# A change to a kernel

A Trainium2 kernel in raw Bass. Each change is traced through the code before it is run; then its result is given, and at the end why.

## The inputs

From the reference program:

~~~python
kernel_name = 'mk_xattn_ffn_d1_seqx_r8_6e47cb'
~~~

The reference program's inputs, by name, type and shape:

~~~text
x: float32 [4, 256, 128]
ctx_1024: float32 [4, 512, 128]
L0_xattn_cos: float32 [512, 32]
L0_xattn_sin: float32 [512, 32]
L0_xattn_ln_lat_g: float32 [128]
L0_xattn_ln_lat_b: float32 [128]
L0_xattn_ln_ctx_g: float32 [128]
L0_xattn_ln_ctx_b: float32 [128]
L0_xattn_Wq: float32 [128, 1024]
L0_xattn_Wkv: float32 [128, 2048]
L0_xattn_Wo: float32 [1024, 128]
L0_xattn_bo: float32 [128]
L0_ffn_gamma1: float32 [128]
L0_ffn_Wq: float32 [128, 128]
L0_ffn_bq: float32 [128]
L0_ffn_Wdown: float32 [128, 64]
L0_ffn_bdown: float32 [64]
L0_ffn_Wup: float32 [64, 256]
L0_ffn_bup: float32 [256]
L0_ffn_Wo: float32 [128, 128]
L0_ffn_bo: float32 [128]
L0_ffn_gamma2: float32 [128]
L0_ffn_Wg: float32 [128, 8]
L0_ffn_bg: float32 [8]
L0_ffn_We: float32 [8, 128, 128]
~~~

## The kernel

This version passes the check below. Parts that the changes do not touch are left out, as marked.

~~~python
import concourse.bass as bass
from concourse import mybir
from contextlib import ExitStack
fp32 = mybir.dt.float32
fp32r = mybir.dt.float32r
ALU = mybir.AluOpType
ACT = mybir.ActivationFunctionType
AX = mybir.AxisListType.X
NB = 4
NT = 256
NS = 512
D = 128
H = 16
DH = 64
HALF = DH // 2
INNER = H * DH
PAIRS = H // 2
NPAIR = NB * PAIRS
TT = NT // 128
SC = NS // 128
LN_EPS = 1e-5
RMS_EPS = 1e-6
SCALE = DH ** -0.5
EXP_LOW = 1.6701700790245659e-05
EXP_HIGH = 59874.141715197818
G = 16
GD = D // G
L = 64
NE = 8
SCALE2 = GD ** -0.5
KV_AHEAD = 2
LAST_SLOT = NPAIR + 2 * PAIRS + 1
POST_STEPS = {
# ... lines 34 to 38 left out
LATE_STEPS = {
# ... lines 40 to 42 left out
OWN_STEPS = {
# ... lines 44 to 50 left out
    "sum_1b": [(6, "early"), (6, "end"), (6, "mid")],
    "exp_0": [(5, "end"), (6, "end"), (5, "c")],
    "exp_1": [(6, "c"), (7, "c"), (5, "c")],
    "weigh_0a": [(6, "mid"), (7, "first"), (6, "late")],
    "weigh_0b": [(7, "mid"), (8, "late"), (6, "end")],
    "weigh_sum_1": [(7, "end"), (8, "early"), (8, "early")],
    "reduce_0": [(7, "mid"), (9, "first"), (7, "early")],
    "reduce_1": [(8, "early"), (10, "mid"), (8, "mid")],
    "root_norm": [(10, "first"), (12, "late"), (9, "early")],
    "gate_exps": [(11, None), (12, None), (16, None)],
    "gates": [(11, "late"), (14, "end"), (11, "late")],
    "add_bias": [(1, -1), (0, 1), (0, -1)],
    "two_norms": [(2, 0), (2, 0), (1, 0)],
    "xl_bias": [(4, -1), (3, -1), (2, 0)],
    "products_1a": [(4, 0), (4, 1), (4, 0)],
    "products_1b": [(5, -1), (5, -1), (4, 1)],
    "weigh_1a": [(6, -1), (6, 0), (5, 1)],
    "weigh_1b": [(6, -1), (8, 0), (6, 1)],
    "mean_square": [(9, 1), (10, -1), (6, 1)],
    "sum_experts_0": [(13, 1), (15, -1), (13, -1)],
    "sum_experts_1": [(16, -1), (15, -1), (13, 1)],
}
PREP_STEPS = {(4, "c"): "ctx_T", (6, "a"): "lat_T"}
WARM_UP = {"cos_T": 11, "ctx_T": 0, "sin_T": 4, "lat_T": 4}
FIRST_STEPS = [("cos_T", 0), ("ctx_T", 0), ("sin_T", 0), ("lat_T", 0)]
def stands(step, b, slot, place):
    return OWN_STEPS[step][max(0, b - (NB - 3))] == (slot - PAIRS * (b + 1), place)
def side_step(slot, pos):
    for b in range(NB):
        at = (slot - PAIRS * (b + 1), pos)
        name = POST_STEPS.get(at)
        if b == NB - 2 and (at[0] >= 8 or name in LATE_STEPS.values()):
            name = LATE_STEPS.get(at)
        if name:
            return name, b
        name = PREP_STEPS.get((slot - PAIRS * (b - 1), pos)) if b else None
        if name:
            return name, b
    return None
OTHER_BANKS = {
# ... lines 91 to 97 left out
SIDE_BANKS = 6
def side_order():
    steps = list(FIRST_STEPS)
    for slot in range(-KV_AHEAD, LAST_SLOT):
        for pos in "abc":
            if side_step(slot, pos):
                steps.append(side_step(slot, pos))
    order, used = {}, [0] * SIDE_BANKS
    for step in steps:
        k = OTHER_BANKS.get(step, 0)
        order[step] = (k, used[k])
        used[k] += 1
    return order
SIDE = side_order()
def value_units(slot):
    b, p = divmod(slot, PAIRS)
    if p >= PAIRS - 2 and b + 1 < NB:
        first = 8 * (b + 1) + 2 * (p - (PAIRS - 2))
        return [first, first + 1]
    if 1 <= p <= 4 and 0 <= b < NB:
        return [8 * b + 3 + p]
    return []
def value_units_before(slot):
    return sum(len(value_units(s)) for s in range(-KV_AHEAD, slot))
def xattn_ffn(nc, x, ctx, cos, sin, ln_lat_g, ln_lat_b, ln_ctx_g, ln_ctx_b, Wq, Wkv, Wo, bo,
              gamma1, f_Wq, f_bq, f_Wdown, f_bdown, f_Wup, f_bup, f_Wo, f_bo, gamma2, f_Wg, f_bg, f_We, out):
    es = ExitStack()
    with es:
        def sb(name, shape, dt=fp32):
            return es.enter_context(nc.sbuf_tensor(name, shape, dt))
        def pb(name):
            return es.enter_context(nc.psum_tensor(name, [128, 512], fp32))
        def sem(name):
            return es.enter_context(nc.semaphore(name))
# ... lines 132 to 162 left out
        fwe = sb("fwe", [128, NE, D])
        c_stat = sb("c_stat", [128, SC, 6])
        c_mv = sb("c_mv", [128, SC, 2])
        c_rstd = sb("c_rstd", [128, SC])
        ctx_n = sb("ctx_n", [128, SC, D])
        l_stat = sb("l_stat", [128, TT, 6])
        l_mv = sb("l_mv", [128, TT, 2])
        l_rstd = sb("l_rstd", [128, TT])
        lat_2 = sb("lat_2", [128, TT, D])
        ctxT_f = sb("ctxT_f", [128, NS])
        latT_f = sb("latT_f", [128, NT])
        ctxT = sb("ctxT", [128, 2, NS], fp32r)
        latT = sb("latT", [128, 2, NT], fp32r)
        kcos = sb("kcos", [128, 2, NS])
        ksin = sb("ksin", [128, 2, NS])
        krot = sb("krot", [128, 2, NS])
        ks = sb("ks", [128, 3, 2, NS], fp32r)
        qs = sb("qs", [128, 2, 2, 2, NT], fp32r)
        v = sb("v", [128, SC, INNER])
        e = sb("e", [128, 4, SC, NT])
        esum = sb("esum", [128, 4, 2, NT])
        u = sb("u", [128, PAIRS, NT])
        spread_f = u[:, :, 0:128]
        on = sb("on", [128, PAIRS, NT])
        moe = on[:, :, :].rearrange("p g n -> p (g n)").rearrange("p (t e d) -> p t e d", t=TT, e=NE)
        rec = sb("rec", [128, NT])
        recS = sb("recS", [128, 2, NT], fp32r)
        f_stat = sb("f_stat", [128, TT, 6])
        f_mv = sb("f_mv", [128, TT, 2])
        f_rstd = sb("f_rstd", [128, TT])
        xl = sb("xl", [128, 2, TT, D])
        rr1 = sb("rr1", [128, TT])
        ss2 = sb("ss2", [128, TT])
# ... lines 196 to 243 left out
        s_kmul = sem("s_kmul")
        s_krot = sem("s_krot")
        s_khi = sem("s_khi")
        s_klo = sem("s_klo")
        s_qproj = sem("s_qproj")
        s_qhi = sem("s_qhi")
        s_qlo = sem("s_qlo")
        s_vproj = sem("s_vproj")
        s_v = sem("s_v")
        s_score = sem("s_score")
        s_exp = sem("s_exp")
        s_clip = sem("s_clip")
        s_esum = sem("s_esum")
        s_pv = sem("s_pv")
        s_sum = sem("s_sum")
        s_u = sem("s_u")
        s_rec = sem("s_rec")
        s_recS = sem("s_recS")
        s_xb = sem("s_xb")
        s_fstat = sem("s_fstat")
        s_rr1 = sem("s_rr1")
        s_frstd = sem("s_frstd")
        s_xl = sem("s_xl")
        s_hn = sem("s_hn")
        s_xlb = sem("s_xlb")
# ... lines 269 to 288 left out
        def f(ap):
            return ap.bitcast(fp32)
        block = es.enter_context(nc.Block())
        def made(name, b):
            k, n = SIDE[name, b]
            return s_side[k], n + 1
        def taken(name, b):
            k, n = SIDE[name, b]
            return s_side_free[k], n + 1
        def value_bank(n):
            return first_value_banks[n] if n < len(first_value_banks) else pj_k[n % 2]
        @block.sync
        def _(sp):
# ... lines 302 to 304 left out
            def load_ctx(b):
                if b >= 2:
                    sp.wait_ge(s_ctxn, b - 1)
                sp.dma_start(ctx_in[:, b % 2, :, :], ctx_v[:, SC * b:SC * b + SC, :]).then_inc(ld_ctx[b], 16)
            def load_vec(columns):
                for i in columns:
                    col = (ln_ctx_g, ln_ctx_b, ln_lat_g, ln_lat_b, gamma1, gamma2)[i]
                    sp.dma_start(vec[:, i:i + 1], col.rearrange("(p a) -> p a", a=1)).then_inc(ld_vec[i], 16)
# ... lines 313 to 338 left out
        def _(pe):
            def split3(out_ap, w_hi, w_lo, m_hi, m_lo):
                nc.tensor.matmul(out_ap, w_hi, m_hi, start=True, stop=False)
                nc.tensor.matmul(out_ap, w_hi, m_lo, start=False, stop=False)
                return nc.tensor.matmul(out_ap, w_lo, m_hi, start=False, stop=True)
# ... lines 344 to 359 left out
            def queries(j):
                b, p = divmod(j, PAIRS)
                if p == 0:
                    pe.wait_ge(s_latT, b + 1)
                if j == 0:
                    pe.wait_ge(s_wq, 1)
                if j:
                    pe.wait_ge(s_qlo, j)
                for h in range(2):
                    w = wqD[:, :, 2 * p + h, :, :].rearrange("k s t d -> k s (t d)")
                    last = split3(pj_q[:, h * NT:(h + 1) * NT], w[:, 0, :], w[:, 1, :], latT[:, 0, :], latT[:, 1, :])
                last.then_inc(s_qproj, 1)
            def values(n, slot):
                b, unit = divmod(n, 8)
                half, c = divmod(unit, SC)
                if n == 0:
                    pe.wait_ge(s_wv, 1)
                if n >= len(first_value_banks):
                    pe.wait_ge(s_v, n - 1)
                    pe.wait_ge(s_kmul, 2 * min(slot + KV_AHEAD + 1, NPAIR))
                rows = slice(128 * c, 128 * c + 128)
                cols = slice(512 * half, 512 * half + 512)
                split3(value_bank(n)[:, :], ctxT[:, 0, rows], ctxT[:, 1, rows], wvS[:, 0, cols], wvS[:, 1, cols])\
                    .then_inc(s_vproj, 1)
            def scores(j, h):
                if h == 0:
                    pe.wait_ge(s_klo, 2 * j + 2)
                    pe.wait_ge(s_qlo, j + 1)
                for half in range(2):
                    n = 4 * j + 2 * h + half
                    if n < 2:
                        pe.wait_ge(s_v, n + 1)
                    if n >= 2:
                        pe.wait_ge(s_exp, n - 1)
                    for c in range(2):
                        dst = sc_bank[n % 2][:, c * NT:(c + 1) * NT]
                        w = ks[:, j % 3, h, 128 * (2 * half + c):128 * (2 * half + c) + 128]
                        nc.tensor.matmul(dst, w, qs[:, j % 2, 0, h, :], start=True, stop=False)
                        last = nc.tensor.matmul(dst, w, qs[:, j % 2, 1, h, :], start=False, stop=True)
                    last.then_inc(s_score, 1)
            def times_values(j):
                b, p = divmod(j, PAIRS)
                pe.wait_ge(s_clip, 2 * j + 2)
                pe.wait_ge(s_v, 8 * b + (4 if p < PAIRS // 2 else 8))
                if j:
                    pe.wait_ge(s_u, j)
                for c in range(SC):
                    for h in range(2):
                        col = 128 * p + DH * h
                        last = nc.tensor.matmul(pv_bank[DH * h:DH * h + DH, 0:NT], v[:, c, col:col + DH],
                                                e[:, (2 * j + h) % 4, c, :], start=(c == 0), stop=(c == SC - 1))
                last.then_inc(s_pv, 1)
            def sums(j):
                b, p = divmod(j, PAIRS)
                if j < NPAIR - 1:
                    pe.wait_ge(s_esum, 2 * j + 2)
                    source, chunks = esum, 2
                else:
                    pe.wait_ge(s_clip, 2 * j + 2)
                    source, chunks = e, SC
                if p == 1 and b:
                    pe.wait_ge(s_rec, b)
                if j == 1:
                    pe.wait_ge(s_const, 2)
                    pe.wait_ge(s_v, 4)
                w = sum_rows[:, 24 - 8 * (p // 2):56 - 8 * (p // 2)]
                for c in range(chunks):
                    for g in range(4):
                        last = nc.tensor.matmul(sum_bank[32 * g:32 * g + 32, 0:NT], w,
                                                source[:, (2 * (j - 1) + g) % 4, c, :],
                                                start=(p == 1 and c == 0), stop=(p == PAIRS - 1 and c == chunks - 1))
                last.then_inc(s_sum, 1)
            def transposes(side, tiles):
                for t, tile in enumerate(tiles):
                    last = nc.tensor.transpose(side[:, 128 * t:128 * t + 128], tile, ident[:, :])
                return last
            def side_product(name, b):
                k, n = SIDE[name, b]
                side = side_banks[k]
                source = {"query_down": "h_T", "out_proj2": "o_T",
                          "gate": "h2_T"}.get(name)
                if source:
                    pe.wait_ge(*taken(source, b))
                if n:
                    pe.wait_ge(s_side_free[k], n)
                if (name, b) in FIRST_STEPS:
                    pass
                elif 1 <= k <= 2:
                    pe.wait_ge(s_exp, 4 * NPAIR)
                elif k == 3:
                    pe.wait_ge(s_qlo, NPAIR)
                elif k >= 4:
                    pe.wait_ge(s_kmul, 2 * NPAIR)
                    pe.wait_ge(s_v, 8 * NB)
                if name == "ctx_T":
                    pe.wait_ge(s_ctxn, b + 1)
                    last = transposes(side, [ctx_n[:, c, :] for c in range(SC)])
                elif name in ("cos_T", "sin_T"):
                    which = int(name == "sin_T")
# ... lines 459 to 517 left out
            def side_at(slot, pos):
                step = side_step(slot, pos)
                if step:
                    side_product(*step)
# ... lines 522 to 545 left out
        def _(act):
            def own(ins):
                own.n += 1
                ins.then_inc(own_act, 1)
                act.wait_ge(own_act, own.n)
# ... lines 551 to 554 left out
            def key_hi(j):
                act.wait_ge(s_krot, j + 1)
                if j >= 3:
                    act.wait_ge(s_score, 4 * (j - 3) + 4)
                for h in range(2):
                    rows = slice(DH * h, DH * h + DH)
                    nc.scalar.activation(ks[rows, j % 3, h, :], krot[rows, j % 2, :], ACT.Copy).then_inc(s_khi, 1)
            def query_hi(j):
                act.wait_ge(s_qproj, j + 1)
                if j >= 2:
                    act.wait_ge(s_score, 4 * (j - 2) + 4)
                nc.scalar.activation(qs[:, j % 2, 0, :, :].rearrange("p h n -> p (h n)"), pj_q[:, :], ACT.Copy)\
                    .then_inc(s_qhi, 1)
            def value_copy(n):
                b, unit = divmod(n, 8)
                half, c = divmod(unit, SC)
                act.wait_ge(s_vproj, n + 1)
                if b:
                    act.wait_ge(s_pv, PAIRS * (b - 1) + (PAIRS // 2 if half == 0 else PAIRS))
                nc.scalar.activation(v[:, c, 512 * half:512 * half + 512], value_bank(n)[:, :], ACT.Copy).then_inc(s_v, 1)
            def exps(j, h):
                for half in range(2):
                    n = 4 * j + 2 * h + half
                    act.wait_ge(s_score, n + 1)
                    if j >= 2 and h == 0 and half == 0:
                        act.wait_ge(s_pv, j - 1)
                        act.wait_ge(s_esum, 2 * (j - 1))
                    nc.scalar.activation(e[:, (2 * j + h) % 4, 2 * half:2 * half + 2, :].rearrange("p c n -> p (c n)"),
                                         sc_bank[n % 2][:, :], ACT.Exp, scale=SCALE).then_inc(s_exp, 1)
            def attention_copy(j):
                act.wait_ge(s_pv, j + 1)
                if j >= PAIRS:
                    act.wait_ge(*taken(f"norm{j % PAIRS // 2}", j // PAIRS - 1))
                nc.scalar.activation(u[:, j % PAIRS, :], pv_bank[:, 0:NT], ACT.Copy).then_inc(s_u, 1)
            def side_taken(slot, pos):
                step = side_step(slot, pos)
                if step:
                    take(*step)
            def take(name, b):
                k = SIDE[name, b][0]
                side, free = side_banks[k], s_side_free[k]
                if name == "ctx_T":
                    act.wait_ge(*made(name, b))
                    if b == 0:
                        act.wait_ge(ld_vec[0], 16)
                        act.wait_ge(ld_vec[1], 16)
                    else:
                        act.wait_ge(s_ctxT, b)
                    nc.scalar.activation(ctxT_f[:, :], side[:, :], ACT.Identity, scale=CTX_G, bias=CTX_B)\
                        .then_inc(free, 1)
                elif name in ("cos_T", "sin_T"):
                    act.wait_ge(*made(name, b))
                    dst = cosT if name == "cos_T" else sinT
                    nc.scalar.activation(dst[:, :], side[:, :], ACT.Copy).then_inc(free, 1)
                elif name == "lat_T":
# ... lines 610 to 636 left out
                elif name.startswith("moe") and b < NB - 1:
# ... lines 638 to 643 left out
                    for i in range(4):
                        last = nc.scalar.activation(moe[:, t, 4 * half + i, :], side[:, D * i:D * i + D], ACT.Copy,
                                                    scale=gate[:, t, 4 * half + i:4 * half + i + 1])
                        last.then_inc(free if i == 3 else s_moe, 1)
            act.wait_ge(ld["wk"], 16)
            nc.scalar.activation(wkA[:, 0, :], wk_in, ACT.Copy).then_inc(s_wkhi, 1)
# ... lines 650 to 659 left out
            def second_layer(slot, place):
                for b in range(NB):
                    for t in range(TT):
                        if not stands(f"exp_{t}", b, slot, place):
                            continue
                        act.wait_ge(s_attm, TT * b + t + 1)
                        a = att[:, t, :, :].rearrange("p h g -> p (h g)")
                        nc.scalar.activation(a, a, ACT.Exp, scale=SCALE2).then_inc(s_atte, 1)
            def gate_exps(slot):
                for b in range(NB):
                    if stands("gate_exps", b, slot, None):
                        act.wait_ge(s_glm, b + 1)
                        a = gl[:, :, :].rearrange("p t n -> p (t n)")
                        nc.scalar.activation(a, a, ACT.Exp).then_inc(s_gle, 1)
# ... lines 674 to 692 left out
        def products(engine, t, hh):
            q_v = q2[:, t, :].rearrange("p (h d) -> p h d", h=G)[:, 8 * hh:8 * hh + 8, :]
            k_v = kv2[:, t, :].rearrange("p (g c) -> p g c", g=G)[:, :, 0:GD]
            return engine.tensor_tensor(
                prod[:, t, 1024 * hh:1024 * hh + 1024].rearrange("p (h g d) -> p h g d", h=G // 2, g=G),
                q_v.unsqueeze(2).to_broadcast([128, G // 2, G, GD]),
                k_v.unsqueeze(1).to_broadcast([128, G // 2, G, GD]), ALU.mult)
        def weighted_values(engine, t, hh):
            v_v = kv2[:, t, :].rearrange("p (g c) -> p c g", g=G)[:, GD:2 * GD, :]
            return engine.tensor_tensor(
                prod[:, t, 1024 * hh:1024 * hh + 1024].rearrange("p (h d g) -> p h d g", h=G // 2, d=GD),
                att[:, t, 8 * hh:8 * hh + 8, :].unsqueeze(2).to_broadcast([128, G // 2, GD, G]),
                v_v.unsqueeze(1).to_broadcast([128, G // 2, GD, G]), ALU.mult)
        @block.vector
        def _(dve):
            def own(ins):
                own.n += 1
                ins.then_inc(own_dve, 1)
                dve.wait_ge(own_dve, own.n)
            own.n = 0
            def split_lo(dst, whole, hi):
                return nc.vector.tensor_tensor(dst, whole, f(hi), ALU.subtract)
            def statistics(mv, stat, tiles):
                for t, tile in enumerate(tiles):
                    last = nc.vector.bn_stats(stat[:, t, :], tile)
                own(last)
                for t in range(len(tiles)):
                    last = nc.vector.bn_aggr(mv[:, t, :], stat[:, t, :])
                return last
            def normalise(dst, src, mv, rstd, n):
                for t in range(n):
                    last = nc.vector.tensor_scalar(dst[:, t, :], src[:, t, :], mv[:, t, 0:1], rstd[:, t:t + 1],
                                                   ALU.subtract, ALU.mult)
                return last
            def ctx_statistics(b):
                dve.wait_ge(ld_ctx[b], 16)
                statistics(c_mv, c_stat, [ctx_in[:, b % 2, c, :] for c in range(SC)]).then_inc(s_cstat, 1)
            def ctx_normalise(b):
                dve.wait_ge(s_crstd, b + 1)
                if b:
                    dve.wait_ge(*made("ctx_T", b - 1))
                normalise(ctx_n, ctx_in[:, b % 2, :, :], c_mv, c_rstd, SC).then_inc(s_ctxn, 1)
            def tokens_statistics(b):
                if b == 0:
                    dve.wait_ge(ld["x"], 16)
                statistics(l_mv, l_stat, [x_in[:, TT * b + t, :] for t in range(TT)]).then_inc(s_lstat, 1)
            def tokens_normalise(b):
                dve.wait_ge(s_lrstd, b + 1)
                if b:
                    dve.wait_ge(*made("lat_T", b - 1))
                normalise(lat_2, x_in[:, TT * b:TT * b + TT, :], l_mv, l_rstd, TT).then_inc(s_latn, 1)
            def split_ctxT(b):
                dve.wait_ge(*taken("ctx_T", b))
                if b:
                    dve.wait_ge(s_kproj, 2 * PAIRS * b)
                    dve.wait_ge(s_vproj, 8 * b)
                own(nc.vector.tensor_copy(ctxT[:, 0, :], ctxT_f[:, :]))
                split_lo(ctxT[:, 1, :], ctxT_f[:, :], ctxT[:, 0, :]).then_inc(s_ctxT, 1)
            def split_latT(b):
                dve.wait_ge(*taken("lat_T", b))
                if b:
                    dve.wait_ge(s_qproj, PAIRS * b)
                own(nc.vector.tensor_copy(latT[:, 0, :], latT_f[:, :]))
                split_lo(latT[:, 1, :], latT_f[:, :], latT[:, 0, :]).then_inc(s_latT, 1)
            def key_products(j):
                if j == 0:
                    dve.wait_ge(*taken("sin_T", 0))
                if j >= 2:
                    dve.wait_ge(s_krot, j - 1)
                for i, (dst, bank, trig) in enumerate(((kcos, pj_k[0], cosT), (ksin, pj_k[1], sinT))):
                    dve.wait_ge(s_kproj, 2 * j + i + 1)
                    nc.vector.tensor_tensor(dst[:, j % 2, :], bank[:, :], trig[:, :], ALU.mult).then_inc(s_kmul, 1)
            def key_lo(j):
                for h in range(2):
                    dve.wait_ge(s_khi, 2 * j + h + 1)
                    own_rows = slice(DH * h, DH * h + DH)
                    other = slice(DH * (1 - h), DH * (1 - h) + DH)
                    split_lo(ks[other, j % 3, h, :], krot[own_rows, j % 2, :], ks[own_rows, j % 3, h, :])\
                        .then_inc(s_klo, 1)
            def query_lo(j):
                dve.wait_ge(s_qhi, j + 1)
                split_lo(qs[:, j % 2, 1, :, :].rearrange("p h n -> p (h n)"), pj_q[:, :],
                         qs[:, j % 2, 0, :, :].rearrange("p h n -> p (h n)")).then_inc(s_qlo, 1)
            def clip(j, h):
                dve.wait_ge(s_exp, 4 * j + 2 * h + 2)
                a = e[:, (2 * j + h) % 4, :, :].rearrange("p c n -> p (c n)")
                nc.vector.tensor_scalar(a, a, EXP_LOW, EXP_HIGH, ALU.max, ALU.min).then_inc(s_clip, 1)
            def reciprocals(b):
                dve.wait_ge(s_sum, PAIRS // 2 * (b + 1))
                nc.vector.reciprocal(rec[:, :], sum_bank[:, 0:NT]).then_inc(s_rec, 1)
                dve.wait_ge(s_rec, b + 1)
                own(nc.vector.tensor_copy(recS[:, 0, :], rec[:, :]))
                split_lo(recS[:, 1, :], rec[:, :], recS[:, 0, :]).then_inc(s_recS, 1)
            def tokens(b):
                return x_in[:, TT * b:TT * b + TT, :]
            def side_taken(slot, pos):
                step = side_step(slot, pos)
                if step and step[0] != "out_proj":
                    take(*step)
            def flat(ap):
                return ap.rearrange("p t n -> p (t n)")
            def twice(row):
                return row[:, :].unsqueeze(1).to_broadcast([128, TT, row.shape[1]])
            def square_sums(ss, src):
                for t in range(TT):
                    last = nc.vector.tensor_tensor_reduce(out=hn2[:, t, :], in0=src[:, t, :], in1=src[:, t, :], scale=1.0,
                                                          scalar=0.0, op0=ALU.mult, op1=ALU.add,
                                                          accum_out=ss[:, t:t + 1])
                return last
            def take(name, b):
# ... lines 803 to 819 left out
                elif name == "query_down":
# ... lines 821 to 825 left out
                    nc.vector.tensor_tensor(q2[:, :, :], side[:, 0:NT].rearrange("p (t n) -> p t n", t=TT),
                                            twice(fbq_r), ALU.add).then_inc(free, 1)
                elif name == "keyval2":
                    if b:
                        dve.wait_ge(s_prod2, b)
                    dve.wait_ge(*made(name, b))
                    nc.vector.tensor_tensor(kv2[:, :, :], side[:, :].rearrange("p (t n) -> p t n", t=TT),
                                            twice(fbup_r), ALU.add).then_inc(free, 1)
                    dve.wait_ge(*taken(name, b))
                elif name == "out_proj2":
# ... lines 836 to 841 left out
                elif name == "gate":
                    dve.wait_ge(*made(name, b))
                    nc.vector.tensor_tensor(gl[:, :, :], side[:, 0:TT * NE].rearrange("p (t n) -> p t n", t=TT),
                                            twice(fbg_r), ALU.add).then_inc(free, 1)
                    dve.wait_ge(*taken(name, b))
                    own(nc.vector.tensor_reduce(gmax[:, :], gl[:, :, :], AX, ALU.max))
# ... lines 848 to 850 left out
            def gates(b):
                dve.wait_ge(s_gle, b + 1)
                own(nc.vector.tensor_reduce(gden[:, :], gl[:, :, :], AX, ALU.add))
                own(nc.vector.reciprocal(gden[:, :], gden[:, :]))
                nc.vector.tensor_tensor(gate[:, :, :], gl[:, :, :], gden[:, :].unsqueeze(2).to_broadcast([128, TT, NE]),
                                        ALU.mult).then_inc(s_gate, 1)
            def sum_logits(t, hh):
                pr = prod[:, t, 1024 * hh:1024 * hh + 1024].rearrange("p (h g d) -> p h g d", h=G // 2, g=G)
                return nc.vector.tensor_reduce(att[:, t, 8 * hh:8 * hh + 8, :], pr, AX, ALU.add)
            def less_maximum(t):
                own(nc.vector.tensor_reduce(amax[:, t, :], att[:, t, :, :], AX, ALU.max))
                nc.vector.tensor_tensor(att[:, t, :, :], att[:, t, :, :],
                                        amax[:, t, :].unsqueeze(2).to_broadcast([128, G, G]),
                                        ALU.subtract).then_inc(s_attm, 1)
            def weight_sums(b, t):
                dve.wait_ge(s_atte, TT * b + t + 1)
                own(nc.vector.tensor_reduce(aden[:, t, :], att[:, t, :, :], AX, ALU.add))
                own(nc.vector.reciprocal(aden[:, t, :], aden[:, t, :]))
            def reduce_outputs(t):
                o_t = o2[:, t, :].rearrange("p (h d) -> p h d", h=G)
                for hh in range(2):
                    pr = prod[:, t, 1024 * hh:1024 * hh + 1024].rearrange("p (h d g) -> p h d g", h=G // 2, d=GD)
                    last = nc.vector.tensor_reduce(o_t[:, 8 * hh:8 * hh + 8, :], pr, AX, ALU.add)
                own(last)
                return nc.vector.tensor_tensor(o_t, o_t, aden[:, t, :].unsqueeze(2).to_broadcast([128, G, GD]),
                                               ALU.mult)
            def layer_norm_statistics(b):
                dve.wait_ge(*taken("out_proj", b))
                statistics(f_mv, f_stat, [tokens(b)[:, t, :] for t in range(TT)]).then_inc(s_fstat, 1)
            def layer_norm(b):
                dve.wait_ge(s_rr1, b + 1)
                normalise(hn, tokens(b), f_mv, rr1, TT).then_inc(s_hn, 1)
                if b >= 2:
                    dve.wait_ge(s_x23, b - 1)
                dve.wait_ge(s_frstd, b + 1)
                normalise(xl[:, b % 2, :, :], tokens(b), f_mv, f_rstd, TT).then_inc(s_xl, 1)
            def root_norm(b):
                dve.wait_ge(s_rr2, b + 1)
                for t in range(TT):
                    last = nc.vector.tensor_scalar(hn2[:, t, :], xl[:, b % 2, t, :], rr2[:, t:t + 1], None, ALU.mult)
                last.then_inc(s_hn2, 1)
            def mix_experts(b):
                dve.wait_ge(s_x23, b + 1)
                dve.wait_ge(s_gate, b + 1)
                for i in range(NE):
                    for t in range(TT):
# ... lines 897 to 902 left out
                        nc.vector.scalar_tensor_tensor(row, side[:, D * (i % 4):D * (i % 4) + D],
                                                       gate[:, t, i:i + 1], row, ALU.mult, ALU.add).then_inc(s_mix, 1)
            def second_layer(slot, when):
                for b in range(NB):
                    if stands("reciprocals", b, slot, when):
                        reciprocals(b)
                    if stands("statistics", b, slot, when):
                        layer_norm_statistics(b)
                    if stands("layer_norm", b, slot, when):
                        layer_norm(b)
                    if stands("products_0", b, slot, when):
                        dve.wait_ge(*taken("keyval2", b))
                        for hh in range(2):
                            last = products(nc.vector, 0, hh)
                        own(last)
                    if stands("sum_0a", b, slot, when):
                        sum_logits(0, 0)
                    if stands("sum_0b", b, slot, when):
                        own(sum_logits(0, 1))
                        less_maximum(0)
                    if stands("sum_1a", b, slot, when):
                        dve.wait_ge(s_prod, b + 1)
                        sum_logits(1, 0)
                    if stands("sum_1b", b, slot, when):
                        own(sum_logits(1, 1))
                        less_maximum(1)
                    if stands("weigh_0a", b, slot, when):
                        weight_sums(b, 0)
                        weighted_values(nc.vector, 0, 0)
                    if stands("weigh_0b", b, slot, when):
                        own(weighted_values(nc.vector, 0, 1))
                    if stands("weigh_sum_1", b, slot, when):
                        weight_sums(b, 1)
                    if stands("reduce_0", b, slot, when):
                        reduce_outputs(0)
                    if stands("reduce_1", b, slot, when):
                        dve.wait_ge(s_prod2, b + 1)
                        reduce_outputs(1).then_inc(s_o2, 1)
                    if stands("root_norm", b, slot, when):
                        root_norm(b)
                    if stands("gates", b, slot, when):
                        gates(b)
                if (slot, when) == (LAST_SLOT - 1, "end"):
                    mix_experts(NB - 1)
# ... lines 947 to 970 left out
            split_latT(0)
            for slot in range(-KV_AHEAD, LAST_SLOT):
                b, p = divmod(slot, PAIRS)
                more = 0 <= b < NB - 1
                if slot + KV_AHEAD < NPAIR:
                    key_products(slot + KV_AHEAD)
                if more and p == 5:
                    split_ctxT(b + 1)
                second_layer(slot, "first")
                if slot == 0:
                    dve.wait_ge(s_const, 3)
                    nc.vector.tensor_copy(spread[:, :, :], spread_f[:, :, :]).then_inc(s_spread, 1)
                if 0 <= slot < NPAIR:
                    clip(slot, 0)
                side_taken(slot, "a")
                second_layer(slot, "early")
                if 0 <= slot + 1 < NPAIR:
                    query_lo(slot + 1)
                if more and p == 6:
                    split_latT(b + 1)
                if 0 <= slot + 1 < NPAIR:
                    key_lo(slot + 1)
                second_layer(slot, "mid")
                if 0 <= slot < NPAIR:
                    clip(slot, 1)
                second_layer(slot, "late")
                side_taken(slot, "b")
                if more:
                    if p == 1:
                        ctx_statistics(b + 1)
                        tokens_statistics(b + 1)
                    if p == 2:
                        ctx_normalise(b + 1)
                        tokens_normalise(b + 1)
                if p == 2 and 1 <= b <= NB:
                    take("out_proj", b - 1)
                side_taken(slot, "c")
                second_layer(slot, "end")
        @block.gpsimd
        def _(pool):
            def own(ins):
                own.n += 1
                ins.then_inc(own_pool, 1)
                pool.wait_ge(own_pool, own.n)
            own.n = 0
            def inverse_root(dst, var, eps):
                own(nc.gpsimd.tensor_scalar_add(dst, var, eps))
                return nc.gpsimd.tensor_tensor(dst, dst, half_p[:, 0:dst.shape[1]], ALU.pow)
            def ctx_rstd(b):
                pool.wait_ge(s_cstat, b + 1)
                inverse_root(c_rstd[:, :], c_mv[:, :, 1], LN_EPS).then_inc(s_crstd, 1)
            def two_norms(dst, var, eps):
                own(nc.gpsimd.tensor_scalar(dst, var, 1.0 + eps, LN_EPS * eps, ALU.mult, ALU.add))
                return nc.gpsimd.tensor_tensor(dst, dst, half_p[:, 0:dst.shape[1]], ALU.pow)
            def tokens_rstd(b):
                pool.wait_ge(s_lstat, b + 1)
                two_norms(l_rstd[:, :], l_mv[:, :, 1], LN_EPS).then_inc(s_lrstd, 1)
            def mean_square_root(dst, ss):
                own(nc.gpsimd.tensor_scalar(dst[:, :], ss[:, :], 1.0 / D, RMS_EPS, ALU.mult, ALU.add))
                return nc.gpsimd.tensor_tensor(dst[:, :], dst[:, :], half_p[:, 0:TT], ALU.pow)
            nc.gpsimd.memset(half_p[:, :], -0.5)
            own(nc.gpsimd.memset(ident[:, :], 0.0))
            nc.gpsimd.affine_select(out=ident[:, :], in_=ident[:, :], compare_op=ALU.not_equal, fill=1.0, base=0,
                                    pattern=[[-1, 128]], channel_multiplier=1).then_inc(s_const, 1)
            own(nc.gpsimd.memset(sum_rows[:, :], 0.0))
            nc.gpsimd.memset(sum_rows[:, 24:32], 1.0).then_inc(s_const, 1)
            own(nc.gpsimd.memset(spread_f[:, :, :], 0.0))
            sp_v = spread_f[:, :, :].rearrange("k (i q) (h c) -> k i q h c", q=2, h=2)
            nc.gpsimd.affine_select(out=sp_v, in_=sp_v, compare_op=ALU.not_equal, fill=1.0, base=0,
                                    pattern=[[-8, PAIRS // 2], [-64, 2], [-32, 2], [0, DH]], channel_multiplier=1)\
                .then_inc(s_const, 1)
            ctx_rstd(0)
            tokens_rstd(0)
            pool.wait_ge(s_wvhi, 1)
            nc.gpsimd.tensor_tensor(wvS[:, 1, :], wv_in, f(wvS[:, 0, :]), ALU.subtract).then_inc(s_wv, 1)
            def rotate(j):
                pool.wait_ge(s_kmul, 2 * j + 2)
                if j >= 2:
                    pool.wait_ge(s_klo, 2 * (j - 1))
                nc.gpsimd.tensor_tensor(krot[:, j % 2, :], kcos[:, j % 2, :], ksin[:, j % 2, :], ALU.add)\
                    .then_inc(s_krot, 1)
            def chunk_sums(j, h):
                n = 2 * j + h
                pool.wait_ge(s_clip, n + 1)
                if j >= 2 and h == 0:
                    pool.wait_ge(s_sum, j // 2)
                nc.gpsimd.tensor_tensor(esum[:, n % 4, :, :], e[:, n % 4, 0:2, :], e[:, n % 4, 2:4, :], ALU.add)\
                    .then_inc(s_esum, 1)
            def sum_experts(b, t):
                pool.wait_ge(*taken(f"moe{2 * t + 1}", b))
                pool.wait_ge(s_moe, 6 * (TT * b + t + 1))
                n = NE
                while n > 1:
                    n //= 2
                    own(nc.gpsimd.tensor_tensor(moe[:, t, 0:n, :], moe[:, t, 0:n, :], moe[:, t, n:2 * n, :], ALU.add))
                nc.gpsimd.tensor_tensor(x_in[:, TT * b + t, :], x_in[:, TT * b + t, :], moe[:, t, 0, :], ALU.add)\
                    .then_inc(s_y, 1)
            def second_layer(slot, part):
                for b in range(NB):
                    if stands("add_bias", b, slot, part):
                        if b == 0:
                            pool.wait_ge(ld["bias"], 16 * 6)
                        pool.wait_ge(s_latn, b + 1)
                        tokens = x_in[:, TT * b:TT * b + TT, :]
                        nc.gpsimd.tensor_tensor(tokens, tokens, bo_r[:, :].unsqueeze(1).to_broadcast([128, TT, D]),
                                                ALU.add).then_inc(s_xb, 1)
                    if stands("two_norms", b, slot, part):
                        pool.wait_ge(s_fstat, b + 1)
                        two_norms(rr1[:, :], f_mv[:, :, 1], RMS_EPS).then_inc(s_rr1, 1)
                        inverse_root(f_rstd[:, :], f_mv[:, :, 1], LN_EPS).then_inc(s_frstd, 1)
                    if stands("xl_bias", b, slot, part):
                        pool.wait_ge(s_xl, b + 1)
                        nc.gpsimd.tensor_tensor(xl[:, b % 2, :, :], xl[:, b % 2, :, :],
                                                fbo_r[:, :].unsqueeze(1).to_broadcast([128, TT, D]), ALU.add)\
                            .then_inc(s_xlb, 1)
                    if stands("products_1a", b, slot, part):
                        pool.wait_ge(*taken("keyval2", b))
                        products(nc.gpsimd, 1, 0)
                    if stands("products_1b", b, slot, part):
                        products(nc.gpsimd, 1, 1).then_inc(s_prod, 1)
                    if stands("weigh_1a", b, slot, part):
                        pool.wait_ge(s_atte, TT * b + 2)
                        weighted_values(nc.gpsimd, 1, 0)
                    if stands("weigh_1b", b, slot, part):
                        weighted_values(nc.gpsimd, 1, 1).then_inc(s_prod2, 1)
                    if stands("mean_square", b, slot, part):
                        pool.wait_ge(s_ss2, b + 1)
                        mean_square_root(rr2, ss2).then_inc(s_rr2, 1)
                        tokens = x_in[:, TT * b:TT * b + TT, :]
                        nc.gpsimd.tensor_tensor(tokens, tokens, xl[:, b % 2, :, :], ALU.add).then_inc(s_x23, 1)
                    for t in range(TT):
                        if b < NB - 1 and stands(f"sum_experts_{t}", b, slot, part):
                            pool.wait_ge(s_x23, b + 1)
                            sum_experts(b, t)
            for slot in range(-KV_AHEAD, LAST_SLOT):
                b, p = divmod(slot, PAIRS)
                if slot + KV_AHEAD < NPAIR:
                    rotate(slot + KV_AHEAD)
                second_layer(slot, -1)
                if 0 <= slot < NPAIR - 2:
                    chunk_sums(slot, 0)
                second_layer(slot, 0)
                if 0 <= slot < NPAIR - 2:
                    chunk_sums(slot, 1)
                second_layer(slot, 1)
                if 0 <= b < NB - 1:
                    if p == 1:
                        ctx_rstd(b + 1)
                        tokens_rstd(b + 1)
_INS = ['x', 'ctx_1024', 'L0_xattn_cos', 'L0_xattn_sin', 'L0_xattn_ln_lat_g', 'L0_xattn_ln_lat_b',
        'L0_xattn_ln_ctx_g', 'L0_xattn_ln_ctx_b', 'L0_xattn_Wq', 'L0_xattn_Wkv', 'L0_xattn_Wo', 'L0_xattn_bo',
        'L0_ffn_gamma1', 'L0_ffn_Wq', 'L0_ffn_bq', 'L0_ffn_Wdown', 'L0_ffn_bdown', 'L0_ffn_Wup', 'L0_ffn_bup',
        'L0_ffn_Wo', 'L0_ffn_bo', 'L0_ffn_gamma2', 'L0_ffn_Wg', 'L0_ffn_bg', 'L0_ffn_We']
_OUTS = [((4, 256, 128), 'float32')]
def kernel(**inputs):
    import numpy as _np
# ... lines 1127 to 1131 left out
    for name in _INS:
        a = _np.ascontiguousarray(inputs[name])
        arrays[f"in_{name}_dram"] = a
        args.append(nc.dram_tensor(f"in_{name}_dram", a.shape, _mybir.dt.from_np(a.dtype), kind="ExternalInput").ap())
    for i, (shape, dtype) in enumerate(_OUTS):
        dt = _mybir.dt.from_np(_np.dtype(dtype))
        args.append(nc.dram_tensor(f"out_{i}_dram", shape, dt, kind="ExternalOutput").ap())
# ... lines 1139 to 1143 left out
~~~

## The check

Each version is built for the chip and then run in the instruction-level simulator with its race detector on. The run must end, and the outputs must be finite and agree with the reference within bounds. A version can fail by a data race, a semaphore race, a deadlock, NaN or inf, wrong values, a read of memory that it has not written, or a refusal by the build. The simulator fills memory that was never written with NaN and refuses most reads of bytes that still belong to an earlier tile.

## Change 1, to the kernel above

~~~diff
--- before.py
+++ after.py
@@ -179,8 +179,7 @@
         ks = sb("ks", [128, 3, 2, NS], fp32r)
         qs = sb("qs", [128, 2, 2, 2, NT], fp32r)
         v = sb("v", [128, SC, INNER])
-        e = sb("e", [128, 4, SC, NT])
-        esum = sb("esum", [128, 4, 2, NT])
+        e = sb("e", [128, 6, SC, NT])
         u = sb("u", [128, PAIRS, NT])
         spread_f = u[:, :, 0:128]
         on = sb("on", [128, PAIRS, NT])
@@ -253,7 +252,6 @@
         s_score = sem("s_score")
         s_exp = sem("s_exp")
         s_clip = sem("s_clip")
-        s_esum = sem("s_esum")
         s_pv = sem("s_pv")
         s_sum = sem("s_sum")
         s_u = sem("s_u")
@@ -407,27 +405,22 @@
                     for h in range(2):
                         col = 128 * p + DH * h
                         last = nc.tensor.matmul(pv_bank[DH * h:DH * h + DH, 0:NT], v[:, c, col:col + DH],
-                                                e[:, (2 * j + h) % 4, c, :], start=(c == 0), stop=(c == SC - 1))
+                                                e[:, (2 * j + h) % 6, c, :], start=(c == 0), stop=(c == SC - 1))
                 last.then_inc(s_pv, 1)
             def sums(j):
                 b, p = divmod(j, PAIRS)
-                if j < NPAIR - 1:
-                    pe.wait_ge(s_esum, 2 * j + 2)
-                    source, chunks = esum, 2
-                else:
-                    pe.wait_ge(s_clip, 2 * j + 2)
-                    source, chunks = e, SC
+                pe.wait_ge(s_clip, 2 * j + 2)
                 if p == 1 and b:
                     pe.wait_ge(s_rec, b)
                 if j == 1:
                     pe.wait_ge(s_const, 2)
                     pe.wait_ge(s_v, 4)
                 w = sum_rows[:, 24 - 8 * (p // 2):56 - 8 * (p // 2)]
-                for c in range(chunks):
+                for c in range(SC):
                     for g in range(4):
                         last = nc.tensor.matmul(sum_bank[32 * g:32 * g + 32, 0:NT], w,
-                                                source[:, (2 * (j - 1) + g) % 4, c, :],
-                                                start=(p == 1 and c == 0), stop=(p == PAIRS - 1 and c == chunks - 1))
+                                                e[:, (2 * (j - 1) + g) % 6, c, :],
+                                                start=(p == 1 and c == 0), stop=(p == PAIRS - 1 and c == SC - 1))
                 last.then_inc(s_sum, 1)
             def transposes(side, tiles):
                 for t, tile in enumerate(tiles):
@@ -576,10 +569,10 @@
                 for half in range(2):
                     n = 4 * j + 2 * h + half
                     act.wait_ge(s_score, n + 1)
-                    if j >= 2 and h == 0 and half == 0:
-                        act.wait_ge(s_pv, j - 1)
-                        act.wait_ge(s_esum, 2 * (j - 1))
-                    nc.scalar.activation(e[:, (2 * j + h) % 4, 2 * half:2 * half + 2, :].rearrange("p c n -> p (c n)"),
+                    if j >= 3 and h == 0 and half == 0:
+                        act.wait_ge(s_pv, j - 2)
+                        act.wait_ge(s_sum, (j - 1) // 2)
+                    nc.scalar.activation(e[:, (2 * j + h) % 6, 2 * half:2 * half + 2, :].rearrange("p c n -> p (c n)"),
                                          sc_bank[n % 2][:, :], ACT.Exp, scale=SCALE).then_inc(s_exp, 1)
             def attention_copy(j):
                 act.wait_ge(s_pv, j + 1)
@@ -773,10 +766,6 @@
                 dve.wait_ge(s_qhi, j + 1)
                 split_lo(qs[:, j % 2, 1, :, :].rearrange("p h n -> p (h n)"), pj_q[:, :],
                          qs[:, j % 2, 0, :, :].rearrange("p h n -> p (h n)")).then_inc(s_qlo, 1)
-            def clip(j, h):
-                dve.wait_ge(s_exp, 4 * j + 2 * h + 2)
-                a = e[:, (2 * j + h) % 4, :, :].rearrange("p c n -> p (c n)")
-                nc.vector.tensor_scalar(a, a, EXP_LOW, EXP_HIGH, ALU.max, ALU.min).then_inc(s_clip, 1)
             def reciprocals(b):
                 dve.wait_ge(s_sum, PAIRS // 2 * (b + 1))
                 nc.vector.reciprocal(rec[:, :], sum_bank[:, 0:NT]).then_inc(s_rec, 1)
@@ -980,8 +969,6 @@
                 if slot == 0:
                     dve.wait_ge(s_const, 3)
                     nc.vector.tensor_copy(spread[:, :, :], spread_f[:, :, :]).then_inc(s_spread, 1)
-                if 0 <= slot < NPAIR:
-                    clip(slot, 0)
                 side_taken(slot, "a")
                 second_layer(slot, "early")
                 if 0 <= slot + 1 < NPAIR:
@@ -991,8 +978,6 @@
                 if 0 <= slot + 1 < NPAIR:
                     key_lo(slot + 1)
                 second_layer(slot, "mid")
-                if 0 <= slot < NPAIR:
-                    clip(slot, 1)
                 second_layer(slot, "late")
                 side_taken(slot, "b")
                 if more:
@@ -1049,13 +1034,10 @@
                     pool.wait_ge(s_klo, 2 * (j - 1))
                 nc.gpsimd.tensor_tensor(krot[:, j % 2, :], kcos[:, j % 2, :], ksin[:, j % 2, :], ALU.add)\
                     .then_inc(s_krot, 1)
-            def chunk_sums(j, h):
-                n = 2 * j + h
-                pool.wait_ge(s_clip, n + 1)
-                if j >= 2 and h == 0:
-                    pool.wait_ge(s_sum, j // 2)
-                nc.gpsimd.tensor_tensor(esum[:, n % 4, :, :], e[:, n % 4, 0:2, :], e[:, n % 4, 2:4, :], ALU.add)\
-                    .then_inc(s_esum, 1)
+            def clip(j, h):
+                pool.wait_ge(s_exp, 4 * j + 2 * h + 2)
+                a = e[:, (2 * j + h) % 6, :, :].rearrange("p c n -> p (c n)")
+                nc.gpsimd.tensor_scalar(a, a, EXP_HIGH, EXP_LOW, ALU.min, ALU.max).then_inc(s_clip, 1)
             def sum_experts(b, t):
                 pool.wait_ge(*taken(f"moe{2 * t + 1}", b))
                 pool.wait_ge(s_moe, 6 * (TT * b + t + 1))
@@ -1107,11 +1089,11 @@
                 if slot + KV_AHEAD < NPAIR:
                     rotate(slot + KV_AHEAD)
                 second_layer(slot, -1)
-                if 0 <= slot < NPAIR - 2:
-                    chunk_sums(slot, 0)
+                if 0 <= slot < NPAIR:
+                    clip(slot, 0)
                 second_layer(slot, 0)
-                if 0 <= slot < NPAIR - 2:
-                    chunk_sums(slot, 1)
+                if 0 <= slot < NPAIR:
+                    clip(slot, 1)
                 second_layer(slot, 1)
                 if 0 <= b < NB - 1:
                     if p == 1:
~~~

### Trace

1. The diff, hunk by hunk.
- `e` goes from 4 to 6 slots of `[SC, NT]` and `esum` is removed.
- Semaphore `s_esum` is removed.
- `times_values` reads `e` modulo 6. `sums` always waits on `s_clip` and reads four chunks of `e` modulo 6.
- `exps` waits from `j >= 3` on `s_pv >= j - 2` and `s_sum >= (j - 1) // 2`, and writes modulo 6.
- `clip` leaves the vector engine, both its definition and its two calls.
- `chunk_sums` on gpsimd becomes `clip`, with min before max, over slot modulo 6.
- The gpsimd loop calls `clip(slot, 0)` and `clip(slot, 1)` for all slots below NPAIR = 32, where `chunk_sums` ran only below 30.

2. Space. Before, `e` took 4*4*256*4 = 16384 bytes and `esum` 4*2*256*4 = 8192, together 24576. Now `e` takes 6*4*256*4 = 24576. The total is equal.

3. Is slot reuse of `e` safe? `exps(j)` writes slots 2j%6 and (2j+1)%6, last used by pair j-3.
- j=3 writes slots 0 and 1. `s_pv >= 1` means `times_values(0)` is done, and `s_sum >= 1` means `sums(1)` is done, which covers pairs 0 and 1.
- j=4 writes slots 2 and 3 of pair 1, with `s_pv >= 2` and `s_sum >= 1`. `sums(1)` is the reader.
- j=5 writes the slots of pair 2, with `s_sum >= 2`, so `sums(3)` is done.
- j=31 replaces pair 28, with `s_pv >= 29` and `s_sum >= 15`, so `sums(29)` is done, which read pairs 28 and 29.

The gpsimd clip of pair j-3 finished before `times_values(j-3)`, which waits on `s_clip`. The ring holds.

4. Does `sums` read the right slots? For j=1 the indices are 0,1,2,3. For j=15 they are (28+g)%6 = 4,5,0,1, where pairs 14 and 15 stand. For j=31 they are (60+g)%6 = 0,1,2,3, again right. The wait `s_clip >= 2j + 2` covers both pairs, since `clip` counts up in order on one engine. Each g has its own quadrant of `sum_bank`, and `start` is set once per quadrant at p=1, c=0. The sum over four chunks equals the old sum over two pre-added chunks. Values agree.

5. Is the gpsimd clip legal and equal? `e` is SBUF fp32, no PSUM operand is involved, and the immediates are constants. Since EXP_LOW < EXP_HIGH, min then max gives the same result as max then min. It works in place, so each Q7 core touches only its own partitions. `pool.wait_ge(s_exp, 4 * j + 2 * h + 2)` orders it behind both halves of the exp. No race here.

6. What goes with the removed waits? `esum` had `s_sum >= j // 2` on gpsimd, and its bytes are gone. The `s_esum` wait in `exps` protected the `chunk_sums` read of `e`, and that reader is gone. No printed line still names `s_esum`.

7. What now stands in front of `clip` on gpsimd? The engine's queue is in order, and a wait inside `second_layer(slot, -1)` or `second_layer(slot, 0)` holds back the clips. Before, the vector engine clipped independently of those waits. For b=0 and b=1, `stands` picks entry 0; for b=2 entry 1; for b=3 entry 2.
- `two_norms`, b=0: (2, 0), slot 10. It waits on `s_fstat >= 1`, which follows `take("out_proj", 0)` late in vector slot 10. `clip(10, 1)` stands behind it. If the PE issues `times_values(10)` in slot 11, the out_proj product precedes it and this closes. The PE loop is left out.
- `weigh_1a`, b=0: (6, -1), slot 14. It waits on `s_atte >= 2`, from `exp_1` at (6, "c"), ACT slot 14. `clip(14, 0)` stands behind it. ACT slot 14 needs at most pair 13's attention copy if the copy lags by one slot. It closes under that lag.

8. The same step for b=2. `weigh_1a` entry 1 is (6, 0), so slot 24+6 = 30. `exp_1` entry 1 is (7, "c"), so ACT slot 24+7 = 31. The gpsimd order is therefore:
- `clip(30, 0)`,
- `second_layer(30, 0)` with `pool.wait_ge(s_atte, TT * b + 2)`, that is `s_atte >= 6`,
- then `clip(30, 1)`, `clip(31, 0)` and `clip(31, 1)`.

The sixth increment of `s_atte` comes only from the ACT instruction in slot 31, place "c". `s_clip` stays at 61 until then.

9. Can ACT reach slot 31 "c" with `s_clip` at 61? `times_values(30)` waits on `s_clip >= 62`, and `attention_copy(30)` waits on `s_pv >= 31`. `exps(31, ·)` itself needs only `s_pv >= 29` and `s_sum >= 15`, which are satisfied. So the question is whether ACT issues `attention_copy(30)`, or a `take` of a PE product queued behind `times_values(30)`, before place "c" of slot 31. The PE and ACT loops are left out. The old limit, `exps(j)` waiting for `s_pv >= j - 1`, requires `times_values(j-2)` before `exps(j)` can run. That fits `times_values(slot-1)` and its copy in each slot, so the copy of pair 30 falls in slot 31, and "c" is the last of the side positions.

With that order the cycle is: gpsimd waits on `s_atte` 6; ACT waits in `attention_copy(30)` on `s_pv` 31; the PE waits on `s_clip` 62; gpsimd would give 62 only after its own wait.

10. Did the former code have this cycle? Its gpsimd calls were `if 0 <= slot < NPAIR - 2`, so the last `chunk_sums` was slot 29, and `sums(31)` read `e` directly behind the vector engine's clips. No `rotate` and no `chunk_sums` stood behind the gpsimd wait of slot 30. The new loop puts three clips there. Nothing printed closes this.

11. Does the vector side add anything? `sum_1b` for b=2 is (6, "end"), slot 30, and feeds `s_attm` 6. That slot no longer waits on clips, so it is not the blocker; the blocker is ACT's place in its own queue.

12. Weighing. The ring, the sums, the operands and the space hold. The risk is queue order: `clip(30, 1)` behind a wait met only in ACT slot 31. With a copy lag of one slot it is a certain cycle on every schedule; only a longer lag, or a copy placed after "c", would avoid it. No race or wrong value competes. The forecast is a hang near slot 30, with the hidden loops as the remaining doubt.

Verdict before the run: it deadlocks (chance of passing: 27 in 100).

### Result

The version deadlocked.

~~~text
DeadlockException: Deadlock detected!
simulate(): machine quiescent with 12 timeline(s) still parked — deadlock:
  Core 0: ACT waits for PE, PE waits for PL, PL waits for ACT.
  Core 0: ACT is stuck at I-3293 (EventSemaphore, just before kernel.py:581): s_pv (Sem160) is 30 and must be >= 31. PE I-2319 (Matmult, kernel.py:407) would add 1, but comes 8 instructions after I-2311, where PE is stuck; 1 more instruction would add to it.
  Core 0: PE is stuck at I-2311 (EventSemaphore, just before kernel.py:407): s_clip (Sem159) is 61 and must be >= 62. PL I-4663 (TensorScalarPtr, kernel.py:1040) would add 1, but comes 1 instruction after I-4661, where PL is stuck; 2 more instructions would add to it.
  Core 0: PL is stuck at I-4661 (TensorTensor, kernel.py:695): s_atte (Sem175) is 5 and must be >= 6. ACT I-3296 (Activation, kernel.py:660) would add 1, but comes 2 instructions after I-3293, where ACT is 
~~~

## Trying a fix

Steps 8 to 10 found this ring: PL holds at s_atte 5 of 6, ACT at s_pv 30 of 31, PE at s_clip 61 of 62. The message is cut after ACT. Batch 2's `weigh_1a` must follow every clip; `(7, 1)` does and still precedes `weigh_1b` at `(8, 0)`.

~~~diff
--- before.py
+++ after.py
@@ -65,5 +65,5 @@
     "products_1a": [(4, 0), (4, 1), (4, 0)],
     "products_1b": [(5, -1), (5, -1), (4, 1)],
-    "weigh_1a": [(6, -1), (6, 0), (5, 1)],
+    "weigh_1a": [(6, -1), (7, 1), (5, 1)],
     "weigh_1b": [(6, -1), (8, 0), (6, 1)],
     "mean_square": [(9, 1), (10, -1), (6, 1)],
~~~

Clips 62 to 64 now stand before the wait for `s_atte` 6, so neither `times_values(30)` nor the copy of pair 30 depends on it. `weigh_1b` follows in slot 32 and `reduce_1` in slot 34, so the producer order stays. Counts and space do not change. Batches 0 and 1 already passed their waits. The doubt left is a fault in the unreached tail or an alias in lines left out; it weighs little. Chance of passing: 87 in 100.

The patched version passed the check.

The run confirms the cycle and that moving `weigh_1a` alone, one entry, cures it; the patched version was not run on a chip. "must follow every clip" is too strong: the ring needs only `clip(30, 1)` first, so `(6, 1)` is another place, not run, and its safety rests on left-out loops. Given up is only the chance for gpsimd to start batch 2's `weigh_1a` before the two clips of pair 31; before `clip(30, 1)` its wait could never be met. The ring of six slots stays.

## Why change 1 failed

Each engine issues its queue in program order; the Trainium skill's PSUM page states strict FIFO for ScalarE and GpSimdE, and the waits in the code do the rest. In the passing kernel the same `weigh_1a` entry did no harm: the vector engine clipped, and gpsimd's `chunk_sums` ended at slot 29, so nothing that `times_values` needs followed the wait. A chip would hang too, since the cycle needs no timing.

The trace in hindsight. Steps 8 to 10 decided it: slot 30 against slot 31, and three clips behind the wait.

Step 7 is false in "the vector engine clipped independently of those waits". The vector queue also held `dve.wait_ge(s_rr1, b + 1)`, `dve.wait_ge(s_prod, b + 1)` and `dve.wait_ge(s_prod2, b + 1)`, for increments that gpsimd gives after those waits. For b = 2 the freedom from the `s_atte` wait did hold, since `reduce_1` entry 1, which waits on `s_prod2`, is slot 34, past the last clip.

Step 9 is incomplete where it says that `exps(31, ·)` needs only `s_pv` and `s_sum`: each half also has `act.wait_ge(s_score, n + 1)`, an increment from the PE.

Steps 7 and 9 rested on a guess about the left-out PE and ACT loops: a copy lag of one slot. The result settles the part that matters: `attention_copy(30)` stands before the sixth `s_atte` activation. The ring of six slots, checked in steps 3 and 4, is borne out by the patched version, which keeps it and passed.

To carry over. When a step moves to another engine's in-order queue, check each wait that stands before it there: the increment that the wait needs must not depend on the moved step, directly or through the queues of other engines. Do this for every batch entry of the schedule table, the last slots included.
